# A change to a kernel

A Trainium2 kernel in Tile. Each change is traced through the code before it is run; then its result is given, and at the end why.

## The inputs

From the reference program:

~~~python
kernel_name = 'mk_gnn_preln_d1_gnn_r8_0cdbfd'
_drawn_inputs = setup_inputs
def setup_inputs(seed: int=0):
    np.random.seed(seed)
    _w = jnp.asarray
    def _rec_inputs():
        import jax
        import jax.numpy as jnp
        _gk = jax.random.key(seed)
        x = -0.0008691 + 1 * jax.random.normal(jax.random.fold_in(_gk, 1), (6250, 128), jnp.float32)
        _s = jax.random.randint(jax.random.fold_in(_gk, 2), (100000,), 0, 6250, jnp.int32)
        _d = jax.random.randint(jax.random.fold_in(_gk, 3), (100000,), 0, 6250, jnp.int32)
        _loop = jnp.arange(6250, dtype=jnp.int32)
        src = jnp.concatenate([_s, _d, _loop])
        dst = jnp.concatenate([_d, _s, _loop])
        _o = jnp.argsort(dst, stable=True)
        src = src[_o]
        dst = dst[_o]
        return (x, src, dst)
    x, src, dst = _rec_inputs()
    def _L0_gnn_setup():
        import jax, jax.numpy as jnp
        import numpy as np
        N_NODES = 1250
        N_EDGES = 80000
        IN_CH = 128
        OUT_CH = 128
        key = jax.random.key(seed)
        k1, k2, k3, k4 = jax.random.split(key, 4)
        x = jax.random.normal(k1, (N_NODES, IN_CH), dtype=jnp.float32)
        edge_index = jax.random.randint(k2, (2, N_EDGES), 0, N_NODES, dtype=jnp.int64)
        bound = 1.0 / np.sqrt(2 * IN_CH)
        W = jax.random.uniform(k3, (OUT_CH, 2 * IN_CH), dtype=jnp.float32, minval=-bound, maxval=bound)
        b = jax.random.uniform(k4, (OUT_CH,), dtype=jnp.float32, minval=-bound, maxval=bound)
        return {'x': x, 'W': W, 'b': b, 'edge_index': edge_index}
    _L0_gnn_all = _L0_gnn_setup()
    _L0_gnn_in = {k: v for k, v in _L0_gnn_all.items() if k in ('W', 'b')}
    del _L0_gnn_all
    return {'x': x, 'src': src, 'dst': dst, 'L0_gnn_W': _L0_gnn_in['W'], 'L0_gnn_b': _L0_gnn_in['b']}
def setup_inputs(seed=0):
    import zlib
    import numpy as np
    out = dict(_drawn_inputs(seed))
    spreads = {}
    factors = {}
    for name, (base, spread) in spreads.items():
        noise = np.random.default_rng([zlib.crc32(name.encode()), seed]).standard_normal(out[name].shape)
        drawn = base * np.exp(spread * noise) if base else spread * noise
        out[name] = jnp.asarray(drawn.astype(out[name].dtype))
    for name, factor in factors.items():
        out[name] = (out[name] * factor).astype(out[name].dtype)
    return out
~~~

## The kernel

This version passes the check below. Parts that the changes do not touch are left out, as marked.

~~~python
import math
from contextlib import ExitStack
import concourse.bass as bass
import concourse.tile as tile
from concourse import mybir
from concourse.masks import make_identity
F32 = mybir.dt.float32
BF16 = mybir.dt.bfloat16
I32 = mybir.dt.int32
I16 = mybir.dt.int16
F16 = mybir.dt.float16
F32R = mybir.dt.float32r
AF = mybir.ActivationFunctionType
ALU = mybir.AluOpType
PSUM = bass.MemoryType.PSUM
DRAM = bass.MemoryType.DRAM
P = 128
FMAX = float.fromhex("0x1.fffffep+127")
BMAX = float.fromhex("0x1p+125")
BIG = 1.0e38
EPS = 1e-5
MAGIC = 12582912.0
L = 125
# ... lines 24 to 29 stand in the diff
TL = 10
NEAR = 4
def divisor_near(n, target, most):
    return min((d for d in range(1, most + 1) if n % d == 0), key=lambda d: abs(d - target))
def gnn_kernel(tc, x, src, dst, W, b, out):
    nc = tc.nc
    N, C = x.shape
    E = src.shape[0]
    Q = N // L
    assert C == P and Q * L == N and Q <= 50 and P * LD >= N and E >= WIN
    SB = divisor_near(E, max(math.isqrt(E), 1 + E // 400), 2048)
    NB = E // SB
    assert NB <= 512
    W2 = WIN
    NBLK = W2 // P
    assert W2 % P == 0
    NS = REST
    NG = NS // U
    assert NS % U == 0
    lo = [max(0, b * P * N // E - NEAR) for b in range(NBLK)]
    hi = [min(LD - 1, (b + 1) * P * N // E + NEAR) for b in range(NBLK)]
    within_ = [[b for b in range(NBLK) if lo[b] <= d <= hi[b]] for d in range(LD)]
    NBM = max(len(w) for w in within_)
    assert all(w and w == list(range(w[0], w[-1] + 1)) for w in within_)
# ... lines 54 to 59 stand in the diff
    A_ = nc.scalar
    T_ = nc.tensor
    def at(ap, offset, pattern):
        return bass.AP(tensor=ap.tensor, offset=ap.offset + offset, ap=pattern)
    def gather(o, table, idx):
        G_.indirect_dma_start(out=o, out_offset=None, in_=table,
                              in_offset=bass.IndirectOffsetOnAxis(ap=idx, axis=0))
    with ExitStack() as ctx:
        const = ctx.enter_context(tc.tile_pool(name="const", bufs=1))
        dram = ctx.enter_context(tc.tile_pool(name="dram", bufs=1, space=DRAM))
        Bt = dram.tile([N, C], F32, name="Bt")
        At = dram.tile([N, C], F32, name="At")
        SelD = dram.tile([KF, Q, L + 1], F16, name="SelD")
        M = dram.tile([P * NS + 1, C], F32, name="M")
        M_v = M[:P * NS].rearrange("(p k) c -> p k c", k=NS)
        bad = const.tile([1, 1], I32, name="bad")
        ident = const.tile([P, P], F32, name="ident")
        with ExitStack() as body:
            body.enter_context(tc.manual_schedule())
            keep = body.enter_context(tc.tile_pool(name="keep", bufs=1))
            rows = body.enter_context(tc.tile_pool(name="rows", bufs=GB))
            identb = keep.tile([P, P], BF16, name="identb")
            Bp = keep.tile([L + 1, 2, Q, C], F32R, name="Bp")
            Sel = keep.tile([KF, Q, L + 1], F16, name="Sel")
            TQ = keep.tile([P, NBLK, P], BF16, name="TQ")
            TD = keep.tile([P, NBLK, P], BF16, name="TD")
            TV = keep.tile([P, NBLK, P], BF16, name="TV")
            Vf = [keep.tile([KF, TL * LD], F16, name=f"Vf{i}") for i in range(2)]
            vbias = keep.tile([Q, 3], F32, name="vbias")
            sbias = keep.tile([P, Q], F32, name="sbias")
            dd = keep.tile([P, LD, 1], BF16, name="dd")
# ... lines 91 to 97 stand in the diff
            ones = keep.tile([P, P], F32, name="ones")
            nbias = keep.tile([P, LD + 1], F32, name="nbias")
            ends = keep.tile([P, LD + 1], F32, name="ends")
            last_e = keep.tile([P, LD], I32, name="last_e")
            has = keep.tile([P, LD], F32, name="has")
            rowbase = keep.tile([P, 1], F32, name="rowbase")
            R48 = keep.tile([P, LD % U, C], F32, name="R48")
            Gt = [None] * NG
            state = {"gathered": 0, "ran": 0, "prev": None}
            def gather_group():
                i = state["gathered"]
                state["gathered"] = i + 1
                G = rows.tile([P, U, C], F32, name="G")
# ... lines 111 to 117 stand in the diff
                    return
                state["ran"] = k + 1
                i, j = divmod(k, U)
                G = Gt[i]
                if state["prev"] is not None:
                    V.scalar_tensor_tensor(G[:, j], state["prev"], slim[:, k:k + 1], G[:, j],
                                           op0=ALU.min, op1=ALU.max)
                state["prev"] = G[:, j]
                if j == U - 1:
                    nc.sync.dma_start(M_v[:, i * U:i * U + U], G)
            Rt = []
            def extract(d):
                g, j = divmod(d, U)
                if j == 0:
                    Rt.append(rows.tile([P, U, C], F32, name="G") if g < LD // U else R48)
                gather(Rt[g][:, j], M[:, :], last_e[:, d:d + 1])
            tiles = [(l0, min(TL, P - l0)) for l0 in range(0, P, TL)]
            cols = [nl * LD for _, nl in tiles]
            hotx = ExitStack()
            oneh, hots = {}, []
            def onehots(t):
# ... lines 139 to 149 left out
                def ends_():
                    for a, f in ((0, 1.0), (Q, -1.0)):
                        G_.memset(oq[:, a], f)
                def sgn(a):
                    A_.activation(oq[:, a, :, :nl], TQ[:, :, ls], AF.Sign, scale=2.0, bias=sbias[:, a:a + 1])
                def val_of(d):
                    bs_ = slice(within_[d][0], within_[d][-1] + 1)
                    o = od[:, d * NBM * TL:d * NBM * TL + NBLK * TL].rearrange("p (b l) -> p b l", l=TL)
                    V.scalar_tensor_tensor(o[:, bs_, :nl], TD[:, bs_, ls], float(d + 1), TV[:, bs_, ls],
                                           op0=ALU.is_equal, op1=ALU.mult)
                def val_last():
                    def every(ap):
                        return ap.rearrange("p (o b) -> p o b", o=1).to_broadcast([P, LD, NBLK])
                    od_last = oneh["last"] = accp.tile([P, LD, NBLK], BF16, name="od_last")
                    V.tensor_tensor(od_last, every(TD[:, :, P - 1]), dd.to_broadcast([P, LD, NBLK]), ALU.is_equal)
# ... lines 165 to 169 left out
            def products(t, bank):
                if t >= len(tiles):
                    return []
                l0, nl = tiles[t]
                n = cols[t]
                m = n // 2
                st = {}
                f = Vf[t % 2]
                def mat(k, b_, odd):
                    if k == 0 and b_ == 0 and not odd:
                        st["v"] = bank()
                    oq, od = oneh[t]
                    l = 2 * k + odd
                    w = hi[b_] - lo[b_] + 1
                    o = st["v"][64 * odd:64 * odd + Q + 1, k * LD + lo[b_]:k * LD + hi[b_] + 1]
                    r = at(od, lo[b_] * NBM * TL + b_ * TL + l, [list(od.ap[0]), [NBM * TL, w]])
                    if l0 + l == P - 1:
                        o = st["v"][64 * odd:64 * odd + Q + 1, k * LD:(k + 1) * LD]
                        r = oneh["last"][:, :, b_]
                    T_.matmul(o, oq[:, :, b_, l], r, start=k == 0 and b_ == 0, stop=b_ == NBLK - 1,
                              skip_group_check=True)
                def out_():
                    for r in (0, 64):
                        A_.copy(vs[r:r + Q + 1, :m], st["v"][r:r + Q + 1, :m])
                def diff():
                    for j in range(2):
                        T_.matmul(st["v"][:, j * m:j * m + m], Diff[:, j], vs[:, :m], start=True, stop=True)
                def rows_u():
                    A_.activation(f[:Q, :n], st["v"][:Q, :n], AF.Identity, bias=vbias[:, 0:1])
                def rows_t():
                    A_.activation(st["v"][:Q, :n], st["v"][:Q, :n], AF.Square, bias=vbias[:, 1:2])
                    A_.activation(f[64:64 + Q, :n], st["v"][:Q, :n], AF.Identity, scale=0.5, bias=vbias[:, 2:3])
                return [lambda k=k, b_=b_, o=o: mat(k, b_, o) for k in range(nl // 2) for b_ in range(NBLK)
                        for o in (0, 1)], [out_, diff, rows_u, rows_t]
            with ExitStack() as pre:
                pool = pre.enter_context(tc.tile_pool(name="pre", bufs=1))
                cmp_ = ExitStack()
                work = cmp_.enter_context(tc.tile_pool(name="work", bufs=3, side="right"))
                ps_d = pre.enter_context(tc.tile_pool(name="ps_d", bufs=1, space=PSUM))
                ps_t = pre.enter_context(tc.tile_pool(name="ps_t", bufs=1, space=PSUM))
                ps_m = pre.enter_context(tc.tile_pool(name="ps_m", bufs=3, space=PSUM))
                dup = ps_d.tile([P, W2], F32, name="dup")
                lasts_i = pool.tile([1, NB], I32, name="lasts_i")
# ... lines 213 to 215 left out
                Bt_q = Bt.rearrange("(q l) c -> l q c", l=L)
                At_q = At.rearrange("(q l) c -> l q c", l=L)
                xg = {}
                def load_x(g, engines):
                    n = min(U, Q - g * U)
                    if g not in xg:
                        xg[g] = rows.tile([P, U, C], F32, name="G") if n == U else pool.tile([P, n, C], F32, name="xt")
                    for e, (p0, p1) in zip(engines, SPLIT):
                        e.dma_start(xg[g][p0:p1, :n], x_q[p0:p1, g * U:g * U + n])
# ... lines 225 to 232 left out
                G_.iota(thr, pattern=[[1, 1]], base=0, channel_multiplier=LD, allow_small_or_imprecise_dtypes=True)
                G_.memset(ones, 1.0)
                make_identity(nc, ident)
                eps = pool.tile([L, 1], F32, name="eps")
                G_.memset(eps, EPS)
                V.memset(badc, 0.0)
                V.tensor_copy(identb, ident)
# ... lines 240 to 244 left out
                part = pool.tile([KF, 1], F32, name="part")
                on = pool.tile([KF, 2], F32, name="on")
                r64 = pool.tile([KF, L + 1], F32, name="r64")
                cm = pool.tile([KF, L + 1], F16, name="cm")
                G_.iota(rr, pattern=[[1, L + 1]], base=-63, channel_multiplier=0, allow_small_or_imprecise_dtypes=True)
                dg = pool.tile([Q, 2, L + 1], F16, name="dg")
                G_.iota(dg[:, 0], pattern=[[2, L + 1]], base=-127, channel_multiplier=0,
                        allow_small_or_imprecise_dtypes=True)
                G_.memset(dg[:, 1], -2.0)
                G_.iota(part, pattern=[[1, 1]], base=0, channel_multiplier=1, allow_small_or_imprecise_dtypes=True)
                none = pool.tile([1, 3, C], F32, name="none")
                for i, v in enumerate((float.fromhex("-0x1.ffep+127"), 0.0, -FMAX / 2)):
                    G_.memset(none[:, i], v)
                lasts_f = pool.tile([1, NB], F32, name="lasts_f")
# ... lines 259 to 265 stand in the diff
                begin = pool.tile([P, 1], F32, name="begin")
                begin_i = pool.tile([P, 1], I32, name="begin_i")
# ... lines 268 to 274 stand in the diff
                LOb = work.tile([P, W2], BF16, name="LOb", bufs=1)
                HIb = work.tile([P, W2], BF16, name="HIb", bufs=1)
# ... lines 277 to 283 stand in the diff
                nmr = pool.tile([L, Q], F32, name="nmr")
                def moments(g):
                    for q in range(g * U, min(g * U + U, Q)):
                        V.bn_stats(stats[:, q], xg[g][:L, q % U])
                    for q in range(g * U, min(g * U + U, Q)):
                        V.bn_aggr(mv[:, q], stats[:, q])
                def group(g):
                    return slice(g * U, min(g * U + U, Q))
                def scales_a(g):
                    A_.activation(rstd[:, group(g)], mv[:, group(g), 1], AF.Sqrt, bias=eps)
                def scales_b(g):
                    r = rstd[:, group(g)]
                    V.reciprocal(r, r)
                    V.scalar_tensor_tensor(nmr[:, group(g)], mv[:, group(g), 0], -1.0, r, op0=ALU.mult, op1=ALU.mult)
                w12 = pool.tile([P, C], F32, name="w12")
                V.tensor_sub(w12, w_sb[:, :C], w_sb[:, C:])
                for i in range(2):
                    V.tensor_scalar(on[:, i:i + 1], part, float(Q + i), None, op0=ALU.is_equal)
                V.tensor_tensor(rr, rr, rr, ALU.mult)
                V.tensor_scalar(r64, rr, 1.0 / 64, None, op0=ALU.mult)
                V.tensor_scalar_add(r64, r64, MAGIC)
                V.tensor_scalar(r64, r64, -MAGIC, -64.0, op0=ALU.add, op1=ALU.mult)
                V.tensor_tensor(rr, rr, r64, ALU.add)
                V.tensor_scalar(rr, rr, -1.0, 1.0, op0=ALU.mult, op1=ALU.add)
                V.tensor_scalar(rr, rr, on[:, 1:2], None, op0=ALU.mult)
                V.scalar_tensor_tensor(cm, r64, on[:, 0:1], rr, op0=ALU.mult, op1=ALU.add)
                bb = pool.tile([1, 3, C], BF16, name="bb")
                bl = pool.tile([1, C], F32, name="bl")
                b3 = pool.tile([3, 2, C], BF16, name="b3")
                V.tensor_copy(bb[:, 0], b_sb)
                V.tensor_sub(bl, b_sb, bb[:, 0])
                V.tensor_copy(bb[:, 1], bl)
# ... lines 316 to 322 stand in the diff
                V.scalar_tensor_tensor(begin, below, float(SB), within, op0=ALU.mult, op1=ALU.add)
                V.tensor_scalar_min(begin, begin, float(E - WIN))
                V.tensor_copy(begin_i, begin)
                gather(dwin, dst.rearrange("(e o) -> e o", o=1), begin_i[:, 0:1])
                gather(swin, src.rearrange("(e o) -> e o", o=1), begin_i[:, 0:1])
# ... lines 328 to 330 left out
                xg[3] = rows.tile([P, U, C], F32, name="G")
# ... lines 332 to 335 left out
                nc.sync.dma_start(M[P * NS:P * NS + 1, :], none[:, 2])
                pb = ps_m.tile([P, 512], F32, name="pm")
                T_.matmul(pb[:1, :P], begin, ident, start=True, stop=True)
# ... lines 339 to 341 left out
                T_.transpose(p[:, :C], w_sb[:, C:], ident)
                T_.transpose(p[:, C:2 * C], w12, ident)
                scales_b(0)
                moments(1)
                V.tensor_copy(bs[:, :P], pb[:1, :P])
                A_.copy(wT, p[:, :2 * C])
                scales_a(1)
                moments(2)
                scales_a(2)
# ... lines 351 to 357 stand in the diff
                G_.memset(Diff, 0.0)
                G_.memset(vs, 0.0)
                for k, f in ((0, 0.5), (1, -0.5), (64, 0.5), (65, -0.5)):
                    o = Diff[:, k // 64, :Q]
                    G_.affine_select(out=o, in_=o, compare_op=ALU.not_equal, fill=f, base=-k, pattern=[[-1, Q]],
                                     channel_multiplier=1)
                G_.iota(dd[:, :, 0], pattern=[[1, LD]], base=1, channel_multiplier=0, allow_small_or_imprecise_dtypes=True)
                G_.memset(adj, 0.0)
                for j, f in enumerate((100.0, -100.0)):
                    G_.affine_select(out=adj[:, j:j + 1], in_=adj[:, j:j + 1], compare_op=ALU.not_equal, fill=f,
                                     base=1 - P, pattern=[[0, 1]], channel_multiplier=1)
                G_.iota(nbias, pattern=[[-2, LD + 1]], base=-1, channel_multiplier=0,
                        allow_small_or_imprecise_dtypes=True)
                G_.iota(rowbase, pattern=[[1, 1]], base=0, channel_multiplier=NS, allow_small_or_imprecise_dtypes=True)
                for i, v in enumerate((62.0, 61.5, -0.125)):
                    G_.memset(vbias[:, i:i + 1], v)
                G_.dma_start(SelD, Sel)
                for i, k in enumerate((0, 64)):
                    G_.dma_start(at(SelD, k * Q * (L + 1), [[(Q + 1) * (L + 1), Q], [1, L + 1]]), dg[:, i])
                for q in range(2):
                    G_.dma_start(SelD[Q + q:Q + q + 1], cm[Q + q:Q + q + 1].rearrange("p (o m) -> p o m", o=1)
                                      .to_broadcast([1, Q, L + 1]))
                G_.dma_start(Sel, SelD)
                dlf = dwin.bitcast(F32)
                dlc = pool.tile([P, WIN], BF16, name="dlc")
# ... lines 383 to 411 stand in the diff
                    for j in range(g):
                        T_.transpose(pt[:, j], s[:, (b0 + j) * P:(b0 + j + 1) * P], identb)
                    A_.copy(t[:, b0:b0 + g], pt[:, :g])
# ... lines 415 to 436 stand in the diff
                    q = 2 * i + j
                    if j == 0:
                        st["xn", i] = lw.tile([L, 2, C], F32, name="xn")
                        st["pt", i] = pts[:, i % 2]
                    A_.activation(st["xn", i][:, j], xg[q // U][:L, q % U], AF.Identity, scale=rstd[:, q:q + 1],
                                  bias=nmr[:, q:q + 1])
                def turn(i):
                    for j in range(2):
                        T_.transpose(st["pt", i][:, j, :L], st["xn", i][:, j], ident[:L, :L])
# ... lines 446 to 448 left out
                def weigh(i, j):
# ... lines 450 to 452 left out
                    T_.matmul(pm[:L, j], st["hT", i][:, j, :L], wT, start=j == 0, stop=False, skip_group_check=True)
                    if j == 1:
                        T_.matmul(pm[:L, :, C:], onesb[:, :L], b3, start=False, stop=False, skip_group_check=True)
                def keep_all(i):
                    if i % 2 == 0:
                        st["ba", i // 2] = lw.tile([L, 4, 2 * C], F32, name="ba", bufs=2)
# ... lines 459 to 461 left out
                def less(i, e):
                    T_.matmul(st["pm", i][:L, :, :C], negid[:L, :L], Bp[:L, e, 2 * i:2 * i + 2], start=False,
                              stop=True, skip_group_check=True)
                def store(i):
                    if i % 2 or i == NH - 1:
# ... lines 467 to 470 left out
                NH = Q // 2
                made = {"ln": 0}
                def step():
                    i = made["ln"]
                    new, mid_, old = i < NH, 0 <= i - 1 < NH, 0 <= i - 2 < NH
                    made["ln"] = i + 1
                    if mid_:
                        relu(i - 1)
                        weigh(i - 1, 0)
                    if old:
                        piece(i - 2, 0)
                        keep_all(i - 2)
                        less(i - 2, 0)
                    if new:
                        norm(i, 0)
                        norm(i, 1)
                    if mid_:
                        weigh(i - 1, 1)
                    if old:
                        piece(i - 2, 1)
# ... lines 491 to 497 stand in the diff
                V.tensor_scalar(dlc, dlf, 0.0, float(LD + 1), op0=ALU.max, op1=ALU.min)
                V.tensor_scalar(qa, swin, -62.0, 0.008, op0=ALU.add, op1=ALU.mult)
                V.tensor_scalar_add(qa, qa, MAGIC)
                V.tensor_scalar_add(q16, qa, -MAGIC)
                V.memset(KA[:, :64], -1.0)
# ... lines 503 to 580 stand in the diff
                V.tensor_scalar(badc[:1, 4:5], bs[:, P - 1:P], float(E - WIN), None, op0=ALU.is_lt)
                V.tensor_scalar(badc[:1, 6:7], bs[:, 0:1], 0.0, None, op0=ALU.is_gt)
                V.tensor_scalar(badc[:1, 8:9], lasts_f[:, NB - 1:NB], float(N - 1), None, op0=ALU.is_lt)
                for c, t, n, v in ((5, nmr, Q, float.fromhex("0x1p10")), (7, w_sb, 2 * C, float.fromhex("0x1p90")), (9, b_sb, C, float.fromhex("0x1p90"))):
                    o = badc[:t.shape[0], c:c + 1]
                    o2 = badc[:t.shape[0], c + 6:c + 7]
                    V.tensor_scalar(junk[:t.shape[0], :n], t, v, None, op0=ALU.is_le, op1=ALU.add, accum_out=o)
                    V.tensor_scalar(junk[:t.shape[0], :n], t, -v, None, op0=ALU.is_ge, op1=ALU.add, accum_out=o2)
                    for a in (o, o2):
# ... lines 590 to 596 stand in the diff
                two = mid.enter_context(tc.tile_pool(name="two", bufs=2, reuse_waits="tile"))
                ps_z = mid.enter_context(tc.tile_pool(name="ps_z", bufs=3, space=PSUM, reuse_waits="tile"))
                ps_s = mid.enter_context(tc.tile_pool(name="ps_s", bufs=2, space=PSUM, reuse_waits="tile"))
                ps_v = mid.enter_context(tc.tile_pool(name="ps_v", bufs=1, space=PSUM, reuse_waits="tile"))
                pairs = [(t, i) for t in range(len(tiles)) for i in range(0, Q, 2)]
                NP_ = Q // 2
                def z_and_onehot(t, i):
                    n = cols[t]
                    oh = ohp.tile([L + 1, 2, 512], F32R, name="oh")
                    for j in range(2):
                        z = ps_z.tile([L + 1, 512], F32, name="z")
                        T_.matmul(z[:, :n], Sel[:, i + j], Vf[t % 2][:, :n], start=True, stop=True)
                        A_.activation(oh[:, j, :n], z[:, :n], AF.Relu)
                    return oh
                def some(fs, left):
                    for f in fs[:math.ceil(len(fs) / max(left, 1))]:
                        fs.pop(0)()
                def sign(c):
                    dump = two.tile([P, NS], BF16, name="dump", bufs=1)
                    A_.activation(dump, sdl, AF.Sign, scale=2.0, bias=nbias[:, c:c + 1], accum_out=ends[:, c:c + 1])
                def load_xo():
                    d0 = (adds[-1][1] if adds else 0)
                    d1 = min(d0 + XG, LD)
                    xo = fin.tile([P, XG, C], F32, name="xo", bufs=2)
# ... lines 621 to 626 left out
                    adds.append((d0, d1, xo))
                def add_xo(n):
                    d0, d1, xo = adds[n]
                    V.tensor_add(xa[:, d0:d1], xa[:, d0:d1], xo[:, :d1 - d0])
                oh = z_and_onehot(*pairs[0])
# ... lines 632 to 638 stand in the diff
                acc2 = None
                for k, (t, i) in enumerate(pairs):
                    n = cols[t]
                    left = NP_ - i // 2
                    if i == 0:
                        acc2 = two.tile([P, 2, 512], F32, name="acc2")
                        if t == len(tiles) - 1:
                            hotx.close()
                            fin = main.enter_context(tc.tile_pool(name="fin", bufs=3, side="right",
                                                                  reuse_waits="tile"))
                            xa = fin.tile([P, LD, C], F32, name="xa", bufs=1)
# ... lines 650 to 652 left out
                        new_products = products(t + 1, lambda: ps_v.tile([P, 512], F32, name="pv"))
                        mats, rest = new_products or ([], [])
# ... lines 655 to 658 left out
                    if (t or not (soon[0] or soon[1])) and i // 2 % 2 == 0:
                        some(mats, (left - 4) / 2)
                    nxt = z_and_onehot(*pairs[k + 1]) if k + 1 < len(pairs) else None
                    for f in rest[:1 if not mats and rest else 0]:
                        rest.pop(0)()
                    ps = ps_s.tile([P, 2, 512], F32, name="ps")
                    for j in range(2):
                        for e in range(2):
                            T_.matmul(ps[:, j, :n], Bp[:, e, i + j], oh[:, j, :n], start=e == 0, stop=e == 1)
                    if i == 0:
# ... lines 669 to 676 stand in the diff
                        for d in range(LD):
                            extract(d)
                    if xa is not None and i in (16, 32):
                        load_xo()
                    for fs in soon:
                        some(fs, 10 - i // 2)
                    for fs, late in zip(hot_fs, (5, 0)):
                        some(fs, left - late)
                    oh = nxt
                    if i == Q - 2:
                        c0 = tiles[t][0] * LD
                        V.tensor_tensor(acc[:, c0:c0 + n].rearrange("p (k two d) -> p two k d", two=2, d=LD),
                                        *(acc2[:, j, :n].rearrange("p (two k d) -> p two k d", two=2, d=LD)
                                          for j in range(2)), ALU.max)
                    if k % 4 == 0 and 0 <= k // 4 - NP_ // 2 <= LD:
                        sign(k // 4 - NP_ // 2)
                    if k // 4 - NP_ // 2 == LD + 1 and k % 4 == 0:
                        V.tensor_scalar(ends, ends, -0.5, 0.5 * NS, op0=ALU.mult, op1=ALU.add)
                        V.tensor_tensor(has, ends[:, 1:], ends[:, :LD], ALU.is_gt)
                        V.tensor_scalar(ends, ends, -1.0, 0.0, op0=ALU.add, op1=ALU.max)
                        V.tensor_scalar(ends, ends, rowbase, float(-P * NS), op0=ALU.add, op1=ALU.add)
                        V.tensor_tensor(has, has, ends[:, 1:], ALU.mult)
                        V.tensor_scalar_add(last_e, has, float(P * NS))
                assert state["ran"] == NS and len(Rt) == 1 + LD // U
                mid.close()
                ps_f = main.enter_context(tc.tile_pool(name="ps_f", bufs=4, space=PSUM, reuse_waits="tile"))
                p = ps_f.tile([P, 4, P], F32, name="pf")
                T_.matmul(p[:1, 0, :16], ones[:, :1], badc, start=True, stop=True)
                acc_v = acc.rearrange("c (p d) -> c d p", d=LD)
# ... lines 706 to 708 left out
                for d0 in range(0, LD, U):
                    g = min(U, LD - d0)
# ... lines 711 to 713 left out
                    o = fin.tile([P, U, C], F32, name="o", bufs=2)
                    for j0 in range(0, g, 4):
                        j1 = min(j0 + 4, g)
                        pf = ps_f.tile([P, 4, P], F32, name="pf")
                        for j in range(j0, j1):
                            T_.transpose(pf[:, j - j0], acc_v[:, d0 + j], ident)
                        V.tensor_tensor(o[:, j0:j1], Rt[d0 // U][:, j0:j1], pf[:, :j1 - j0], ALU.max)
                    if d0 == 0:
                        bsum = fin.tile([1, 1], F32, name="bsum", bufs=1)
# ... lines 723 to 734 left out
        with tc.If(beyond > 0):
            with tc.tile_pool(name="any", bufs=1) as pool, tc.tile_pool(name="any2", bufs=2) as work, \
                    tc.tile_pool(name="ps_a", bufs=2, space=PSUM) as ps_a:
# ... lines 738 to 787 left out
~~~

## The check

Each version is built for the chip and then run in the instruction-level simulator with its race detector on. The run must end, and the outputs must be finite and agree with the reference within bounds. A version can fail by a data race, a semaphore race, a deadlock, NaN or inf, wrong values, a read of memory that it has not written, or a refusal by the build. The simulator fills memory that was never written with NaN and refuses most reads of bytes that still belong to an earlier tile. Tile gives a tile its slot at its first write; tiles of one tag take their slots in the order in which the code first writes them, while other ready work may be reordered; a deadlock over slots is found when the kernel is built.

## Change 1, to the kernel above

~~~diff
--- before.py
+++ after.py
@@ -24,6 +24,8 @@
 LD = 49
 WIN = 1792
 REST = 512
+HALF = 1024
+REST0 = 192
 SH = 43
 U = 8
 GB = 6
@@ -54,6 +56,7 @@
     assert all(w[0] >= v[0] for v, w in zip(within_, within_[1:]))
     KF = 64 + Q
     LASTD = N - (P - 1) * LD
+    K1 = REST - REST0
     SPLIT = ((0, L // 16 * 16), (L // 16 * 16, L))
     V = nc.vector
     G_ = nc.gpsimd
@@ -91,7 +94,15 @@
             adj = keep.tile([P, 2], F32, name="adj")
             Diff = keep.tile([P, 2, P], F32, name="Diff")
             vs = keep.tile([P, TL // 2 * LD], F32, name="vs")
-            ridx = keep.tile([P, REST], I32, name="ridx")
+            ridx = [keep.tile([P, n], I32, name=f"ridx{i}") for i, n in enumerate((REST0, K1))]
+            kpos = keep.tile([P, HALF], F16, name="kpos")
+            acc = keep.tile([P, P * LD], F32, name="acc")
+            csum = acc[:, :W2 // 2].bitcast(F16)
+            first = acc[:, W2 // 2:W2].bitcast(BF16)
+            junk = acc[:, W2:W2 * 3 // 2].bitcast(BF16)
+            dwin = acc[:, W2 * 3 // 2:W2 * 5 // 2].bitcast(I32)
+            qa = acc[:, W2 * 5 // 2:W2 * 7 // 2]
+            nres = [keep.tile([P, 1], F32, name=f"nres{i}") for i in range(2)]
             sdl = keep.tile([P, NS], F32, name="sdl")
             slim = keep.tile([P, NS], F32, name="slim")
             badc = keep.tile([P, 16], F32, name="badc")
@@ -111,7 +122,8 @@
                 Gt[i] = G
                 for j in range(U):
                     k = i * U + j
-                    gather(G[:, j], Bt[:, :], ridx[:, k:k + 1])
+                    part = int(k >= REST0)
+                    gather(G[:, j], Bt[:, :], ridx[part][:, k - part * REST0:k - part * REST0 + 1])
             def stream_step():
                 k = state["ran"]
                 if k == NS:
@@ -259,7 +271,6 @@
                 V.tensor_copy(lasts_f, lasts_i)
                 p = ps_m.tile([P, 512], F32, name="pm")
                 T_.matmul(p[:, :NB], ones[:1, :], lasts_f, start=True, stop=True)
-                junk = pool.tile([P, WIN], BF16, name="junk")
                 below = pool.tile([P, 1], F32, name="below")
                 below_i = pool.tile([P, 1], I32, name="below_i")
                 within = pool.tile([P, 1], F32, name="within")
@@ -268,7 +279,6 @@
                 V.tensor_scalar(junk[:, :NB], p[:, :NB], thr, None, op0=ALU.is_lt, op1=ALU.add, accum_out=below)
                 V.tensor_scalar_min(below, below, float(NB - 1))
                 V.tensor_copy(below_i, below)
-                dwin = pool.tile([P, WIN], I32, name="dwin")
                 swin = pool.tile([P, WIN], I32, name="swin")
                 blk = swin[:, :SB]
                 gather(blk, dst.rearrange("(b s) -> b s", s=SB), below_i[:, 0:1])
@@ -277,7 +287,6 @@
                 for b in range(NBLK):
                     G_.memset(LOb[:, b * P:(b + 1) * P], float(lo[b] + 1))
                     G_.memset(HIb[:, b * P:(b + 1) * P], float(hi[b] + 1))
-                kk = pool.tile([P, REST], F32, name="kk")
                 stats = pool.tile([L, Q, 6], F32, name="stats")
                 mv = pool.tile([L, Q, 2], F32, name="mv")
                 rstd = pool.tile([L, Q], F32, name="rstd")
@@ -316,7 +325,6 @@
                 V.tensor_sub(bb[:, 2], bl, bb[:, 1])
                 moments(0)
                 scales_a(0)
-                qa = pool.tile([P, W2], F32, name="qa")
                 blk_f = qa[:, :SB]
                 V.tensor_copy(blk_f, blk)
                 V.tensor_scalar(junk[:, :SB], blk_f, thr, None, op0=ALU.is_lt, op1=ALU.add, accum_out=within)
@@ -351,7 +359,7 @@
                 for g in (1, 2):
                     scales_b(g)
                 G_.memset(Sel.rearrange("p q m -> p (q m)").bitcast(F32), 0.0)
-                G_.iota(kk, pattern=[[1, REST]], base=1, channel_multiplier=0, allow_small_or_imprecise_dtypes=True)
+                G_.iota(kpos, pattern=[[1, HALF]], base=1, channel_multiplier=0, allow_small_or_imprecise_dtypes=True)
                 for v in Vf:
                     G_.memset(v, 1.0)
                 G_.iota(sbias, pattern=[[-2, Q]], base=1, channel_multiplier=0, allow_small_or_imprecise_dtypes=True)
@@ -383,29 +391,34 @@
                 q16 = pool.tile([P, W2], BF16, name="q16")
                 KA = work.tile([P, 64 + W2], I16, name="KA", bufs=1)
                 KB = work.tile([P, 64 + W2], I16, name="KB", bufs=1)
-                first = pool.tile([P, W2], BF16, name="first")
                 val = pool.tile([P, W2], BF16, name="val")
-                csum = pool.tile([P, W2], F16, name="csum")
-                nres = pool.tile([P, 1], F32, name="nres")
-                def count(e, s):
-                    for c0 in range(0, W2, 512):
-                        c1 = min(c0 + 512, W2)
-                        T_.matmul(dup[:, c0:c1], identb, e[:, c0:c1], start=s == 1, stop=s == SH + 3)
-                def shift(s):
-                    e = work.tile([P, W2], BF16, name="eq")
-                    i1 = KB[:, 65 - s:65 - s + W2] if s % 2 else KA[:, 64 - s:64 - s + W2]
-                    V.tensor_tensor(e, KA[:, 64:], i1, ALU.is_equal)
-                    count(e, s)
-                def deep():
-                    s = SH + 1
-                    e = work.tile([P, W2], BF16, name="eq")
-                    V.memset(e[:, :s], 0.0)
-                    V.tensor_tensor(e[:, s:], dlc[:, s:], dlc[:, :W2 - s], ALU.is_equal)
-                    count(e, s)
-                def off(j, bound, op, s):
-                    e = work.tile([P, W2], BF16, name="eq")
-                    V.scalar_tensor_tensor(e, dlc, adj[:, j:j + 1], bound, op0=ALU.add, op1=op)
-                    count(e, s)
+                def count(e, s, c0, c1):
+                    a = c0
+                    while a < c1:
+                        b = min(a // 512 * 512 + 512, c1)
+                        T_.matmul(dup[:, a:b], identb, e[:, a - c0:b - c0], start=s == 1, stop=s == SH + 3)
+                        a = b
+                def shift(s, c0, c1):
+                    e = work.tile([P, HALF], BF16, name="eq", bufs=4)
+                    i1 = KB[:, 65 - s + c0:65 - s + c1] if s % 2 else KA[:, 64 - s + c0:64 - s + c1]
+                    V.tensor_tensor(e[:, :c1 - c0], KA[:, 64 + c0:64 + c1], i1, ALU.is_equal)
+                    count(e, s, c0, c1)
+                def deep(s, c0, c1):
+                    e = work.tile([P, HALF], BF16, name="eq", bufs=4)
+                    a = max(c0, s)
+                    if a > c0:
+                        V.memset(e[:, :a - c0], 0.0)
+                    V.tensor_tensor(e[:, a - c0:c1 - c0], dlc[:, a:c1], dlc[:, a - s:c1 - s], ALU.is_equal)
+                    count(e, s, c0, c1)
+                def off(j, bound, op, s, c0, c1):
+                    e = work.tile([P, HALF], BF16, name="eq", bufs=4)
+                    V.scalar_tensor_tensor(e[:, :c1 - c0], dlc[:, c0:c1], adj[:, j:j + 1], bound[:, c0:c1],
+                                           op0=ALU.add, op1=op)
+                    count(e, s, c0, c1)
+                def tests(c0, c1):
+                    return [lambda s=s: shift(s, c0, c1) for s in range(1, SH + 1)] + [
+                        lambda: deep(SH + 1, c0, c1), lambda: off(0, LOb, ALU.is_lt, SH + 2, c0, c1),
+                        lambda: off(1, HIb, ALU.is_gt, SH + 3, c0, c1)]
                 def turned(s, t, b0):
                     g = min(4, NBLK - b0)
                     pt = ps_m.tile([P, 4, P], BF16, name="ptb", tag="pm")
@@ -415,22 +428,24 @@
                 res = junk
                 pk = dwin
                 sh_ = qa.bitcast(I32)
-                def move(i):
-                    n = W2 - (1 << i)
-                    V.tensor_scalar(sh_[:, :n], pk[:, 1 << i:], 1 << (19 + i), None, op0=ALU.bitwise_and)
-                    V.copy_predicated(pk[:, :n], sh_[:, :n], pk[:, 1 << i:])
-                def spread():
-                    V.tensor_scalar(ridx, pk[:, :REST], 8191, None, op0=ALU.bitwise_and)
-                    V.tensor_scalar(nres, csum[:, W2 - 1:W2], -1.0, float(W2), op0=ALU.mult, op1=ALU.add)
-                    V.tensor_scalar(sh_[:, :REST], pk[:, :REST], 13, 63, op0=ALU.logical_shift_right,
-                                    op1=ALU.bitwise_and)
-                    V.tensor_scalar(kk, kk, nres, 63.0, op0=ALU.is_gt, op1=ALU.mult)
-                    V.tensor_tensor(sdl, sh_[:, :REST], kk, ALU.max)
-                    s = slim[:, 1:NS]
-                    V.tensor_tensor(s, sdl[:, 1:NS], sdl[:, :NS - 1], ALU.is_equal)
+                def place(n, take):
+                    V.scalar_tensor_tensor(pk[:, :n], dlc[:, :n], 8192.0, swin[:, :n], op0=ALU.mult, op1=ALU.add)
+                    V.tensor_tensor(sh_[:, :n], csum[:, :n], take[:, :n], ALU.mult)
+                    V.tensor_scalar(sh_[:, :n], sh_[:, :n], 19, None, op0=ALU.logical_shift_left)
+                    V.tensor_tensor(pk[:, :n], pk[:, :n], sh_[:, :n], ALU.bitwise_or)
+                def move(i, n, cap):
+                    last = (n - 1).bit_length() - 1
+                    n = min(n - (1 << i), cap + (2 << last) - (2 << i))
+                    return [lambda: V.tensor_scalar(sh_[:, :n], pk[:, 1 << i:n + (1 << i)], 1 << (19 + i), None,
+                                                    op0=ALU.bitwise_and),
+                            lambda: V.copy_predicated(pk[:, :n], sh_[:, :n], pk[:, 1 << i:n + (1 << i)])]
+                def limits(k0, k1):
+                    s = slim[:, max(k0, 1):k1]
+                    V.tensor_tensor(s, sdl[:, max(k0, 1):k1], sdl[:, max(k0, 1) - 1:k1 - 1], ALU.is_equal)
                     V.tensor_scalar(s, s, -0.5, FMAX, op0=ALU.add, op1=ALU.mult)
                 ln = ExitStack()
                 lw = ln.enter_context(tc.tile_pool(name="lw", bufs=2))
+                lw2 = ln.enter_context(tc.tile_pool(name="lw2", bufs=1))
                 st = {}
                 pts = ps_t.tile([P, 2, 2, P], F32, name="pt")
                 def norm(i, j):
@@ -491,7 +506,7 @@
                         store(i - 2)
                     if new:
                         turn(i)
-                for _ in range(6):
+                for _ in range(7):
                     step()
                 load_x(4, (nc.sync, nc.sync))
                 V.tensor_scalar(dlf, dwin, thr, 1.0, op0=ALU.subtract, op1=ALU.add)
@@ -503,78 +518,115 @@
                 V.memset(KB[:, :64], -1.0)
                 V.scalar_tensor_tensor(KA[:, 64:], dlc, 64.0, q16, op0=ALU.mult, op1=ALU.add)
                 V.tensor_copy(KB[:, 64:], KA[:, 63:63 + W2])
+                f_ = first[:, 1:]
+                V.scalar_tensor_tensor(f_, dlf[:, 1:], 1.0, dlf[:, :WIN - 1], op0=ALU.mult, op1=ALU.is_lt,
+                                       accum_out=badc[:, 0:1])
+                V.scalar_tensor_tensor(f_, dlf[:, 1:], -1.0, dlf[:, :WIN - 1], op0=ALU.add, op1=ALU.is_gt,
+                                       accum_out=badc[:, 2:3])
                 early = [(s, t, b0) for s, t in ((q16, TQ), (dlc, TD)) for b0 in range(0, NBLK, 4)]
-                tests = [lambda s=s: shift(s) for s in range(1, SH + 1)]
-                tests += [deep, lambda: off(0, LOb, ALU.is_lt, SH + 2), lambda: off(1, HIb, ALU.is_gt, SH + 3)]
-                for n, f in enumerate(tests):
+                for n, f in enumerate(tests(0, HALF)):
                     f()
                     if n in (4, 8):
                         load_x(5 + n // 8, (nc.sync, nc.sync))
                     if n % 8 == 5:
                         step()
-                    elif n % 5 == 2 and early:
+                    if n == 28:
+                        moments(3)
+                        scales_a(3)
+                    if n == 32:
+                        scales_b(3)
+                V.tensor_scalar(val, dlc, 1.0, None, op0=ALU.is_ge)
+                V.tensor_scalar(first, dlc, float(LD), None, op0=ALU.is_le)
+                V.tensor_tensor(val, val, first, ALU.mult)
+                def firsts(c0, c1):
+                    V.scalar_tensor_tensor(first[:, c0:c1], dup[:, c0:c1], 0.0, val[:, c0:c1], op0=ALU.is_equal,
+                                           op1=ALU.mult)
+                    V.tensor_tensor(res[:, c0:c1], val[:, c0:c1], first[:, c0:c1], ALU.subtract)
+                firsts(0, HALF)
+                step()
+                kept = work.tile([P, HALF], BF16, name="eq", bufs=4)
+                V.tensor_scalar(kept, res[:, :HALF], -1.0, 1.0, op0=ALU.mult, op1=ALU.add)
+                V.tensor_tensor_scan(csum[:, :HALF], kept, kept, 0.0, op0=ALU.add, op1=ALU.max)
+                step()
+                place(HALF, res)
+                moments(4)
+                scales_a(4)
+                step()
+                for i in range(10):
+                    for f in move(i, HALF, REST0):
+                        f()
+                    if i == 0:
+                        scales_b(4)
+                    if i == 2:
+                        moments(5)
+                        scales_a(5)
+                    if i == 4:
+                        scales_b(5)
+                    if i % 3 < 2:
+                        step()
+                n0 = nres[0]
+                V.tensor_scalar(n0, csum[:, HALF - 1:HALF], -1.0, float(HALF), op0=ALU.mult, op1=ALU.add)
+                item = lw2.tile([P, REST0], F32, name="item")
+                pad = lw2.tile([P, REST0], F32, name="pad")
+                V.tensor_scalar(sh_[:, :REST0], pk[:, :REST0], (1 << 19) - 1, None, op0=ALU.bitwise_and)
+                V.scalar_tensor_tensor(item, kpos[:, :REST0], n0, sh_[:, :REST0], op0=ALU.is_le, op1=ALU.mult)
+                V.tensor_scalar(pad, kpos[:, :REST0], n0, None, op0=ALU.is_gt)
+                V.tensor_tensor_scan(item, pad, item, 0.0, op0=ALU.mult, op1=ALU.add)
+                V.tensor_copy(sh_[:, :REST0], item)
+                V.tensor_scalar(ridx[0], sh_[:, :REST0], 8191, None, op0=ALU.bitwise_and)
+                V.tensor_scalar(sh_[:, :REST0], sh_[:, :REST0], 13, None, op0=ALU.logical_shift_right)
+                V.tensor_copy(sdl[:, :REST0], sh_[:, :REST0])
+                limits(0, REST0)
+                moments(6)
+                scales_a(6)
+                for n, f in enumerate(tests(HALF, W2)):
+                    f()
+                    if n == 3:
+                        scales_b(6)
+                    if n % 6 == 1 and made["ln"] < NH + 2:
+                        step()
+                    elif n % 5 == 3 and early:
                         turned(*early.pop(0))
-                    if n in (16, 32):
-                        moments(3 + n // 32)
-                        scales_a(3 + n // 32)
-                    if n in (18, 34):
-                        scales_b(3 + n // 32)
-                assert not early
+                assert not early and made["ln"] == NH + 2
+                while state["gathered"] < GB - 1:
+                    gather_group()
                 cmp_.close()
                 hots.append(hotx.enter_context(tc.tile_pool(name="hot0", bufs=1, side="right", reuse_waits="tile")))
                 signs, vals = onehots(0)
-                V.tensor_scalar(val, dlc, 1.0, None, op0=ALU.is_ge)
-                V.tensor_scalar(first, dlc, float(LD), None, op0=ALU.is_le)
-                V.tensor_tensor(val, val, first, ALU.mult)
-                V.scalar_tensor_tensor(first, dup, 0.0, val, op0=ALU.is_equal, op1=ALU.mult)
-                V.tensor_tensor(res, val, first, ALU.subtract)
+                firsts(HALF, W2)
                 V.scalar_tensor_tensor(qa, q16, float(-L), swin, op0=ALU.mult, op1=ALU.add)
                 V.scalar_tensor_tensor(val, qa, float(-L), first, op0=ALU.add, op1=ALU.mult)
-                for n in range(2):
-                    for f in signs[n * 12:n * 12 + 12]:
-                        f()
-                    step()
+                for f in signs[:20]:
+                    f()
                 for b0 in range(0, NBLK, 4):
                     turned(val, TV, b0)
-                for g in (5, 6):
-                    moments(g)
-                    scales_a(g)
+                for f in signs[20:]:
+                    f()
+                V.scalar_tensor_tensor(first[:, :HALF], csum[:, :HALF], -1.0, kpos, op0=ALU.mult, op1=ALU.add)
+                V.scalar_tensor_tensor(res[:, :HALF], first[:, :HALF], float(REST0), res[:, :HALF], op0=ALU.is_gt,
+                                       op1=ALU.mult)
                 V.tensor_scalar(first, res, -1.0, 1.0, op0=ALU.mult, op1=ALU.add)
                 V.tensor_tensor_scan(csum, first, first, 0.0, op0=ALU.add, op1=ALU.max)
-                for g in (5, 6):
-                    scales_b(g)
-                f_ = first[:, 1:]
-                V.scalar_tensor_tensor(f_, dlf[:, 1:], 1.0, dlf[:, :WIN - 1], op0=ALU.mult, op1=ALU.is_lt,
-                                       accum_out=badc[:, 0:1])
-                V.scalar_tensor_tensor(f_, dlf[:, 1:], -1.0, dlf[:, :WIN - 1], op0=ALU.add, op1=ALU.is_gt,
-                                       accum_out=badc[:, 2:3])
-                V.scalar_tensor_tensor(pk, dlc, 8192.0, swin, op0=ALU.mult, op1=ALU.add)
-                V.tensor_tensor(sh_, csum, res, ALU.mult)
-                V.tensor_scalar(sh_, sh_, 19, None, op0=ALU.logical_shift_left)
-                V.tensor_tensor(pk, pk, sh_, ALU.bitwise_or)
-                for n in range(2):
-                    for f in signs[24 + n * 13:37 + n * 13]:
-                        f()
-                    step()
+                place(W2, res)
                 for f in vals:
                     f()
                 bank0 = ps_m.tile([P, 512], F32, name="pm")
-                mats, rest = products(0, lambda: bank0)
-                for f in mats:
-                    f()
-                for i in range(11):
-                    move(i)
-                    if made["ln"] < NH + 2:
-                        step()
-                    if 3 <= i < 7:
-                        rest[i - 3]()
-                while made["ln"] < NH + 2:
-                    step()
-                spread()
+                for fs in products(0, lambda: bank0):
+                    for f in fs:
+                        f()
+                def spread():
+                    V.tensor_scalar(ridx[1], pk[:, :K1], 8191, None, op0=ALU.bitwise_and)
+                    V.tensor_scalar(sh_[:, :K1], pk[:, :K1], 13, 63, op0=ALU.logical_shift_right,
+                                    op1=ALU.bitwise_and)
+                def spread2():
+                    s = qa[:, W2 - K1:]
+                    V.tensor_scalar(nres[1], csum[:, W2 - 1:W2], -1.0, float(W2), op0=ALU.mult, op1=ALU.add)
+                    V.tensor_scalar(badc[:, 1:2], nres[1], float(K1), None, op0=ALU.is_gt)
+                    V.tensor_scalar(s, kpos[:, :K1], nres[1], 63.0, op0=ALU.is_gt, op1=ALU.mult)
+                    V.tensor_tensor(sdl[:, REST0:], sh_[:, :K1], s, ALU.max)
+                later = [f for i in range(11) for f in move(i, W2, K1)]
+                later += [spread, spread2, lambda: limits(REST0, NS)]
                 ln.close()
-                while state["gathered"] < 2:
-                    gather_group()
-                V.tensor_scalar(badc[:, 1:2], nres, float(REST), None, op0=ALU.is_gt)
                 V.tensor_tensor(bs[:, P:], bs[:, 1:P], bs[:, :P - 1], ALU.subtract)
                 V.tensor_scalar(junk[:1, :P - 1], bs[:, P:], float(WIN), None, op0=ALU.is_ge, op1=ALU.add,
                                 accum_out=badc[:1, 3:4])
@@ -590,7 +642,6 @@
                         V.tensor_scalar(a, a, -1.0, float(n), op0=ALU.mult, op1=ALU.add)
             with ExitStack() as main:
                 accp = main.enter_context(tc.tile_pool(name="accp", bufs=1, reuse_waits="tile"))
-                acc = accp.tile([P, P * LD], F32, name="acc")
                 hots.append(hotx.enter_context(tc.tile_pool(name="hot1", bufs=1, side="right", reuse_waits="tile")))
                 mid = ExitStack()
                 ohp = mid.enter_context(tc.tile_pool(name="ohp", bufs=3, reuse_waits="tile"))
@@ -632,7 +683,7 @@
                 soon, hot_fs = list(onehots(1)), [[], []]
                 mats, rest = [], []
                 def due(k):
-                    return min(NS, int(2.05 * min(k, NP_) + 1.6 * max(k - NP_, 0)))
+                    return min(NS, 16 + int(2.0 * min(k, NP_) + 1.6 * max(k - NP_, 0)))
                 XG = 13
                 adds = []
                 xa = None
@@ -669,8 +720,11 @@
                         V.tensor_copy(acc2[:, :, :n], ps[:, :, :n])
                     else:
                         V.tensor_tensor(acc2[:, :, :n], acc2[:, :, :n], ps[:, :, :n], ALU.max)
+                    if later:
+                        later.pop(0)()
                     while state["ran"] < due(k + 1):
                         if state["gathered"] < NG and state["ran"] >= (state["gathered"] - GB + 1) * U:
+                            assert state["gathered"] * U + U <= REST0 or not later
                             gather_group()
                         stream_step()
                     if state["ran"] == NS and not Rt:
~~~

### Trace

1. The hunks in order.
   - Constants `HALF=1024`, `REST0=192`, `K1=320`.
   - `keep`: `ridx` becomes two tiles. `kpos` and two `nres` are new. `acc` moves here from `accp`, with views `csum`, `first`, `junk`, `dwin`, `qa`.
   - `gather_group` picks `ridx[part]`.
   - The pool tiles `junk`, `dwin`, `kk`, `qa`, `first`, `csum`, `nres` go.
   - An iota fills `kpos`.
   - `count/shift/deep/off` take column ranges, with tag `eq` at [P,1024] and bufs=4.
   - `place`, `limits` and pool `lw2` are new, and `move` is rewritten.
   - The driver runs in two halves, and the second compaction is deferred in `later`.
   - `due` gains 16, and the k loop pops `later` and asserts.

2. Views of `acc`. A row holds 128*49 = 6272 words. The views take 0:896, 896:1792, 1792:2688, 2688:4480 and 4480:6272. They are disjoint and end exactly at `P*LD`. `csum` has 1792 F16 elements, `first` and `junk` 1792 BF16. The shapes match.

3. Space. Growth in `keep` is 25088+2048+64 = 27200 B. Removed from `pool`: 3584+7168+2048+7168+3584+3584+32 = 27168. `eq` goes from 3*3584 to 4*2048, down 2560. `lw2` adds 1536. The net in the comparison phase is -992 B.
   In the last tile the printed sum is const+keep+rows about 139712, `od_last` 1376, `ohp` 12288, `two` 9216, `xa` 25088, `xo` 13312, `o` 8192, `bsum` 32, which is about 209216. The Trainium skill gives about 208 KiB usable, 212992. This phase grew by 2112 B and has about 3.7 KB left, though some `fin` lines are left out.

4. Does halving break the duplicate counts? `dup` is 1792 F32 columns. The first half writes columns 0:512 and 512:1024, the second 1024:1536 and 1536:1792, so no bank serves both halves. Each chunk gets `start` at s=1 and `stop` at s=46. The `eq` index `a-c0` gives 0:512, 512:1024, then 0:512, 512:768. `KB[65-s+c0]` equals `KA[64-s+c0]`. `deep` with c0=1024 reads `dlc[980:1748]` and needs no memset. `firsts(0, HALF)` reads banks 0 and 1 only after their s=46 matmuls, while later matmuls write banks 2 and 3. Closed.

5. Are the LN steps fed in time? Seven steps do i=0..6. Tests n=5,13,21,29,37,45 do 7..12. Group 3 is first needed at i=12 (n=45), and `scales_b(3)` is at n=32. Steps 13, 14, 15 follow. `scales_b(4)` at move 0 precedes step 16. Moves 0,1,3,4,6,7,9 do 16..22. `scales_b(5)` at move 4 precedes step 20 at move 6. The second tests n=1,7,13,19 do 23..26. `scales_b(6)` at n=3 precedes step 24 at n=7. `made` reaches 27 = NH+2.
   `turned` fires at n=3,8,18,23,28,33,38,43, since 13 goes to a step. That is eight, the length of `early`. The assert holds.

6. First compaction. `kept` = 1-res, and the scan counts kept entries, at most 1024, exact in F16. `place` packs dlc*8192+swin, at most 50*8192+6249, below 2^19. The shift count stands from bit 19 up. `move(i, 1024, 192)` covers min(1024-2^i, 1216-2^(i+1)). At i=9 that is 192, and at i=0 it is 1023. The requirement after step i is 192 plus the remaining shifts, 1024-2^(i+1), so the bound is exact.
   Could a stale copy overwrite a live item? For a stale A' at x+2^j to hit at x a B that began beyond A, B would already have moved more than 2^j by bits below j, which is impossible since those bits sum to less than 2^j; a B that began before A would be passed by A itself, which is impossible since A's shift exceeds B's by less than their distance. Closed.

7. Padding of part 0. `item` is the packed value for `kpos <= n0` and 0 beyond, and `pad` is 1 beyond. The scan `pad*state+item` repeats the last item. Values stay below 2^19, exact in F32. Its output is `item`, which is also data1 at the same element, so each element is read before it is replaced. The repeated row has the same destination, so the running max is unchanged and `sdl` stays sorted. With n0=0 the values are row 0 and sdl 0, counted before every real destination.

8. Overflow from the first half. `first[:, :HALF]` = kpos-csum, the residual ordinal, stored in BF16. Does rounding move the comparison with 192? BF16 is exact to 256 and larger values stay above 192. So `res` keeps only ordinals above 192. Before that, `val` had already used `first`, and `csum` was not touched by the first `place` or `move`. `place(W2, res)` rebuilds all of `pk` from `dlc` and `swin`. `move(i, 1792, 320)` has last=10 and bound 2368-2^(i+1), giving 320 at i=10. Correct.

9. Overwritten sources. `place(HALF)` destroys `dlf`, because `pk` is `dwin`. Both order checks reading `dlf` were moved ahead of the tests, and no later printed line reads it. `qa` as `sh_` is used only after `q16` is formed. `qa` is rewritten for `val` only after part 0 is extracted, and `val` is finished before the second `place`.

10. Capacity. Roughly 425 residuals are expected per full partition, about 269 of them in the first half, leaving about 233 for 320 places. The clamped last partition has most valid edges in the second half, about 200 residuals. An excess sets `badc[:, 1:2]`, as before.

11. Deferred work against `acc`. `later` has 22+3 = 25 entries, popped at k=0..24. `spread` runs at k=22, `spread2` at k=23, `limits(192, 512)` at k=24. The first write to `acc` is at `i == Q - 2`, k=24, columns 0:490, after that pop in the code; `limits` touches only `sdl` and `slim`. `spread2` puts its scratch in `qa[:, 1472:]`, apart from `sh_[:, :320]`, and reads csum[1791] one trip earlier. The `junk` writes of the bad-input checks lie at 1792:2688, away from `pk`, `sh_` and `csum`. The deferred functions use only `keep` tiles, so closing `pre` frees nothing they read.

12. The stream. Five groups are gathered after the last LN step, so all `Bt` stores are earlier in the code, and they read ridx[0] columns 0..39. At k=0 `due(1)`=18: group 5 is gathered at ran 0, group 6 at ran 8, group 7 at ran 16. Is group 6 asked for before its slot's last reader? Step 8 reads G0 as `prev` after that gather is issued. The step is on VectorE and needs only G1, already gathered, so it does not wait on group 6. The condition was also met in the old code (group 6 at ran >= 8), with six slots in both.
    At k=23 ran is at most 64 and gathered about 13, so the assert (gathered <= 23) holds. Slim is needed up to column 65 before k=24, and 192 are ready. Group 24 is gathered near k=78, after ridx[1] is written. `sign(0)` at k=48 finds all of `sdl` written. `ran` reaches 512 near k=304, after `last_e` at k=248 and before k=325.

13. The `rows` slots before that: xg0..xg5 take six, G0..G4 reuse the first five after step 26, whose norms ended at i=24. `bank0` is taken when no LN `pm` is live. `kept` uses `work` before `cmp_.close()`. `signs[:20]` and `[20:]` cover the whole list, and `vals` follow the TV transposes.

14. Weighing. No fault was found. The riskiest access is the use of `csum`, `pk` and `sh_` inside `acc` during the main loop. It closes by the 25 pops ending at k=24, ahead of `V.tensor_tensor(acc[:, c0:c0+n]...)`. What remains uncertain is the exact space in the omitted `fin` lines and bitcasts of sliced views. The forecast is a pass.

Verdict before the run: it passes the check (chance of passing: 83 in 100).

### Result

The version passed the check.

## Why change 1 passed

A near version read memory that it had not written, or went out of bounds:

~~~text
RuntimeError: Attempt to read data for sbuf tensor nmr_213 (id: 67) accessed memory that's uninitialized
~~~

From that version to this one:

~~~diff
--- before.py
+++ after.py
@@ -558,4 +558,9 @@
                     if i == 0:
                         scales_b(4)
+                    if i == 2:
+                        moments(5)
+                        scales_a(5)
+                    if i == 4:
+                        scales_b(5)
                     if i % 3 < 2:
                         step()
@@ -573,12 +578,10 @@
                 V.tensor_copy(sdl[:, :REST0], sh_[:, :REST0])
                 limits(0, REST0)
-                for g in (5, 6):
-                    moments(g)
-                    scales_a(g)
+                moments(6)
+                scales_a(6)
                 for n, f in enumerate(tests(HALF, W2)):
                     f()
                     if n == 3:
-                        for g in (5, 6):
-                            scales_b(g)
+                        scales_b(6)
                     if n % 6 == 1 and made["ln"] < NH + 2:
                         step()
~~~

The easiest place to break is the interleaving of layer-norm steps with the first compaction. Seven opening steps, six in the first tests and three around `place` make i=0 to 15. The moves with `if i % 3 < 2` run i=16 to 22.

`norm(i, j)` reads `rstd` and `nmr` at q=2i+j, and group 5 holds q=40 to 47. It is first needed by `norm(20, 0)` in the step after move 6. `moments(5)` and `scales_a(5)` at move 2, then `scales_b(5)` at move 4, write it in time. Group 6 is first needed at i=24, at n=7 of the second tests, after `scales_b(6)` at n=3.

The near version left group 5 until `for g in (5, 6)` after `limits(0, REST0)`, and its `scales_b` until n=3. Steps 20 to 22 therefore came first. The message names `nmr` as uninitialized; the reader is likely `norm(20, 0)`, since the message names no instruction.

The rule is the checker's: for most reads the bytes must have been written when the read runs, and here the code must put the write ahead of the read. The code supplies the order. The views inside `acc` also hold: 25 `later` entries are popped by k=24, before that trip's first write to `acc`. The simulator pass does not settle timing or races on a chip.

The trace in hindsight. The forecast was right. Step 5 decided it: its count puts `scales_b(5)` at move 4 before step 20 at move 6, exactly where the near version failed. Step 11 closed the overlap with `acc`.

Step 12 is false in "Slim is needed up to column 65 before k=24". `due(24)` is 64, so the last column used through k=23 is 63; column 65 is used at k=24, after `limits(REST0, NS)`. Step 1 says only that `due` gains 16; the diff also lowers its first slope from 2.05 to 2.0, which step 12's numbers do use.

The result settles, for this build, the space doubt of steps 3 and 14 and the sliced bitcasts. Step 3's `fin` total and step 13's `bank0` claim rested partly on left-out lines, and step 10's residual counts on an estimate without printed working.

To carry over. When software-pipelined steps are moved between other work, count the steps issued at each call site and check that each group's statistics are written before the first step that reads that group.
